# Four-layer graph attention network with per-destination edge softmax and normalisation

A Trainium2 kernel in raw Bass, and a series of changes to it. Each change is traced through the code, then its result is given.

For each layer a node phase projects all blocks of 128 nodes: PE transposes a block into `ps_z`, the result goes to `turned_in`, and PE multiplies it by the weights into one of four PSUM banks chosen by `bank`, closing with a bias matmul from `bias_rows`. Pool and DVE work on each projected block, counting `q_ready`, `q_taken`, `third` and `z_kept`, and SP writes the node table to DRAM. An edge phase then runs in chunks of `CT` tiles: Pool gathers source rows into `ring`, PE forms scores and sums, and DVE runs the softmax with forward and backward max scans. Buffers are heavily shared: `bias_in`, `bias_rest` and `turned_in` all lie in `ring` from `AREA` on. Counting semaphores order the engines, and `link` makes DVE or Pool wait for its own last instruction.

## The inputs

The reference program's inputs, by name, type and shape:

~~~text
x: float32 [3125, 64]
src: int32 [103125]
dst: int32 [103125]
L0_gnn_l0_Wl: float32 [64, 256]
L0_gnn_l0_bl: float32 [256]
L0_gnn_l0_Wr: float32 [64, 256]
L0_gnn_l0_br: float32 [256]
L0_gnn_l0_att: float32 [4, 64]
L0_gnn_l0_bias: float32 [256]
L0_gnn_l1_Wl: float32 [256, 256]
L0_gnn_l1_bl: float32 [256]
L0_gnn_l1_Wr: float32 [256, 256]
L0_gnn_l1_br: float32 [256]
L0_gnn_l1_att: float32 [4, 64]
L0_gnn_l1_bias: float32 [256]
L0_gnn_l2_Wl: float32 [256, 256]
L0_gnn_l2_bl: float32 [256]
L0_gnn_l2_Wr: float32 [256, 256]
L0_gnn_l2_br: float32 [256]
L0_gnn_l2_att: float32 [4, 64]
L0_gnn_l2_bias: float32 [256]
L0_gnn_l3_Wl: float32 [256, 64]
L0_gnn_l3_bl: float32 [64]
L0_gnn_l3_Wr: float32 [256, 64]
L0_gnn_l3_br: float32 [64]
L0_gnn_l3_att: float32 [1, 64]
L0_gnn_l3_bias: float32 [64]
L0_gnn_ln_w: float32 [64]
L0_gnn_ln_b: float32 [64]
~~~

## The kernel

This version passes the check below. Parts that the changes do not touch are left out, as marked.

~~~python
from contextlib import ExitStack
import concourse.bass as bass
from concourse import mybir
F32 = mybir.dt.float32
BF16 = mybir.dt.bfloat16
I32 = mybir.dt.int32
U8 = mybir.dt.uint8
ALU = mybir.AluOpType
ACT = mybir.ActivationFunctionType
AX = mybir.AxisListType
P = 128
CT = 32
GT = 4
NG = CT // GT
HMAX = 4
LAG = NG + 5
PACE = 2 * CT + 1
BIG = 2.0 ** 100
SLOPE_ATT = 0.2
SLOPE_OUT = 0.01
EPS = 1e-5
PARTS = 3
MG = 13
MS = 7
SV = 20
SP_ = 3
SA = 4
DST0 = 2
SRC0 = 10
TURN0 = 13
LIST0 = 15
def ceil_div(a, b):
    return -(-a // b)
def lin(c, a, b):
    i, k = c
    return a * k + b if i is None else i * (2 * a) + (a * k + b)
def shift(c, d):
    return (c[0], c[1] + d)
def program(nc, x, src, dst, layers, ln_w, ln_b, out):
    N, F = x.shape
    E = src.shape[0]
    NB = ceil_div(N, P)
    OT = ceil_div(E, P)
    NC = ceil_div(OT + NB - 1, CT)
    NC += NC % 2
    NT = NC * CT
    TG = ceil_div(NT, P)
    NL = len(layers)
    HS = [lay["att"].shape[0] for lay in layers]
    FS = [h * F for h in HS]
    FP = [max(f, P) for f in FS]
    WR = [FP[l] + HMAX for l in range(NL)]
    WS = [FS[l] + 2 * HS[l] for l in range(NL)]
    KI = [F] + FS[:-1]
    KC = [ceil_div(k, P) for k in KI]
    KP = [min(k, P) for k in KI]
    WROW, WSUM, FMAX = max(WR), max(WS), max(FS)
    AREA = NB * WROW
    EDIV = max(d for d in range(1, P + 1) if E % d == 0)
    EROW = E // EDIV
    LASTN = N - (NB - 1) * P
    NPAD = (OT + 1) * P - E
    W_DMAS = [0]
    for l in range(NL):
        W_DMAS.append(W_DMAS[-1] + 16 * (2 * KC[l] + HS[l]))
    W_DMAS = W_DMAS[1:]
    V_DMAS = 16 * 3
    NK = [f // P for f in FP]
    UNITS_BEFORE = [sum(NC * NG * NK[m] for m in range(l)) for l in range(NL)]
    STARTS = [NB * q // MG for q in range(MG + 1)]
    SELF = [NB * q // MS for q in range(MS + 1)]
    group_of = [q for q in range(MG) for _ in range(STARTS[q], STARTS[q + 1])]
    with ExitStack() as ctx:
        def sb(name, shape, dt=F32):
            return ctx.enter_context(nc.sbuf_tensor(name, shape, dt))
        def sem(name):
            return ctx.enter_context(nc.semaphore(name))
        def dram(name, shape, dt=F32):
            return nc.dram_tensor(name, shape, dt, kind="Internal").ap()
# ... lines 80 to 131 left out
        rescale = sb("rescale", [P, HMAX])
        bias_out = sb("bias_out", [P, FMAX])
        att_hi = sb("att_hi", [P, FMAX])
        att_lo = sb("att_lo", [P, FMAX])
        att_cols = sb("att_cols", [P, 2, 2 * CT - HMAX])
        node_mask = sb("node_mask", [P, NB])
        bias_part = sb("bias_part", [PARTS, 2, 2 * FMAX], BF16)
        bias_rows = sb("bias_rows", [PARTS, 2 * FMAX], BF16)
        ones_rows = sb("ones_rows", [PARTS, P], BF16)
        lnw = sb("lnw", [P, 2, F])
        tiny = sb("tiny", [P, 8])
        ps_z = ctx.enter_context(nc.psum_tensor("ps_z", [P, 3, 512], F32))
        ps_p = ctx.enter_context(nc.psum_tensor("ps_p", [P, 512], F32))
        ps_s = ctx.enter_context(nc.psum_tensor("ps_s", [P, 512], F32))
        ps_m = ctx.enter_context(nc.psum_tensor("ps_m", [P, 512], F32))
        ps_o = ctx.enter_context(nc.psum_tensor("ps_o", [P, 2, 512], F32))
        WIN = NC * (P + 2)
        SPARE = 2 * AREA + P
        assert SPARE + 4 * FMAX + 8 * NB * HMAX + 2 * (NT + 1) <= 2 * CT * WROW and AREA + NB * P + WIN <= SPARE
        spare = ring[:, SPARE:]
        weights = spare[:, 0:4 * FMAX].rearrange("p (k f) -> p k f", k=2)
        small = spare[:, 4 * FMAX:4 * FMAX + 8 * NB * HMAX].rearrange("p (k n) -> p k n", k=8)
        pads = weighted[0:1, 0, :, :].rearrange("o t f -> o (t f)")[:, 0:2 * NPAD].bitcast(I32).rearrange("o (k e) -> o k e", k=2)
        tmp = relu_z[:, :, :, :, :].rearrange("p a t k e -> p (a t k e)").rearrange("p (k f) -> p k f", f=FMAX)
        assert AREA + 4 * FMAX <= CT * WR[0] and max(WR) == WR[0] and (NC - 1) % 2 == 1
        bias_in, bias_rest = (ring[0:PARTS, AREA + k * 2 * FMAX:AREA + (k + 1) * 2 * FMAX] for k in range(2))
        PM_L, PM_F, PM_C, PM_B = P, 2 * P, 3 * P, 3 * P + 2
        PP_PROB, PP_MAX, PP_IOTA, PP_MERGE = 0, P, 2 * P, 3 * P
# ... lines 160 to 165 left out
        counts_sum = sem("counts_sum")
        runs_ready = sem("runs_ready")
        rows_in = sem("rows_in")
        keys_ready = sem("keys_ready")
# ... lines 170 to 177 left out
        key_ready = sem("key_ready")
        key_stored = sem("key_stored")
        blk_stored = sem("blk_stored")
        lists_ready = sem("lists_ready")
        pens_copied = sem("pens_copied")
        pens_ready = sem("pens_ready")
        x_room = sem("x_room")
        x_in = sem("x_in")
        att_room = sem("att_room")
        vectors_in = sem("vectors_in")
        weights_in = sem("weights_in")
        att_ready = sem("att_ready")
        bias_ready = sem("bias_ready")
        h_ready = sem("h_ready")
        turned = sem("turned")
        turned_out = sem("turned_out")
        projected = sem("projected")
        parted = sem("parted")
        second = sem("second")
        q_ready = sem("q_ready")
        rest_ready = sem("rest_ready")
        q_taken = sem("q_taken")
# ... lines 200 to 241 left out
        def area(which, width):
            o = which * AREA
            return ring[:, o:o + NB * width].rearrange("p (b f) -> p b f", b=NB)
        def turned_in(l):
            return ring[:, AREA:AREA + KC[l] * NB * P].rearrange("p (k n) -> p k n", k=KC[l])
        x_place = acc[:, :, 0:F]
        def layer_in(l, b, k):
            return x_place[:, b, :] if l == 0 else area(0, WR[l - 1])[:, b, k * P:k * P + KP[l]]
        def halves(n):
            return [(q, q * P, min((q + 1) * P, n)) for q in range(ceil_div(n, P))]
        def rest_of(b, n):
            return tmp[:, 2 + b % 6, 0:n]
        def bank(b):
            return (ps_o[:, 0, :], ps_o[:, 1, :], ps_s[:, :], ps_m[:, :])[b % 4]
        before_pens = pen_b[:, :, :].rearrange("p c e -> p (c e)").bitcast(F32)
        def prep(o, n, dt=F32):
            v = before_pens[:, o:o + n]
            return v if dt == F32 else v.bitcast(dt)
        TP = TG * P
# ... lines 261 to 290 left out
        def rows(l, x2, t, n):
            s = (x2 * CT + t) * WR[l]
            return ring[:, s:s + n * WR[l]].rearrange("p (t w) -> p t w", t=n)
        def slots(c, old, new):
            def due(g):
                if g < LAG - NG:
                    return (shift(c, -2), g + 2 * NG - LAG) if old else None
                return (shift(c, -1), g + NG - LAG) if new else None
            return [(g, due(g - 1), due(g), due(g + 1)) for g in range(NG)]
        DRAIN = LAG - 1
        def late(l, c, g):
            n = (c[1] - (l + 1) * NC) * NG + g + DRAIN
            return n if n >= 0 else None
# ... lines 304 to 311 left out
        def blocks_of(eng, l, c, t, n):
            _, v = nc.values_load_multi_w_load_instructions(
                block_row[0:1, bass.ds(local(l, c, CT, t + 1), n)], engines={eng.engine}, min_val=0, max_val=NB - 1,
                skip_runtime_bounds_check_because="a count of block ends not after the tile, of NB - 1 in all")
            return v
        def blocks_of_group(eng, l, c, g):
            _, v = nc.values_load_multi_w_load_instructions(
                block_bytes.bitcast(I32)[0:1, bass.ds(local(l, c, NG, g), 1)], engines={eng.engine}, min_val=0,
                max_val=(NB - 1) * 0x01010101,
                skip_runtime_bounds_check_because="four counts of block ends, one per byte, of NB - 1 in all")
            return [(v[0] >> 24 if k == GT - 1 else (v[0] >> 8 * k) & 255 if k else v[0] & 255)
                    .with_bounds(min_val=0, max_val=NB - 1) for k in range(GT)]
        def y_root(q):
            return tiny[:, 6:7] if q == 0 else small[:, 4, 0:NB]
        def par(c):
            return c[1] % 2
        def unit(l, c, g, j):
            return UNITS_BEFORE[l] + ((c[1] - l * NC) * NG + g) * NK[l] + j
        def local(l, c, a, b):
            return lin(shift(c, -l * NC), a, b)
        def at_least(eng, s, value):
            if not isinstance(value, int) or value > 0:
                eng.wait_ge(s, value)
        def broadcast(v, n=P):
            return v.rearrange("(o f) -> o f", o=1).partition_broadcast(n)[:, 0, :]
        @block.sync
        def _(sp):
# ... lines 339 to 353 left out
            def load_vectors(l):
                lay = layers[l]
                for q, name in enumerate(("bl", "br")):
                    sp.dma_start(bias_in[:, q * FS[l]:(q + 1) * FS[l]], broadcast(lay[name], PARTS)).then_inc(vectors_in, 16)
                sp.dma_start(att_hi[:, 0:FS[l]], broadcast(lay["att"].rearrange("h f -> (h f)"))).then_inc(vectors_in, 16)
            def load_weights(l):
                lay = layers[l]
# ... lines 361 to 371 left out
            def local_destinations(l, c, j):
                at_least(sp, oht_ready, lin(c, NG // 2, j - 1))
                sp.dma_start(locbc[:, j % 2, :],
                             loc_d[bass.ds(local(l, c, CT, j * 2 * GT), 2 * GT), :]
                             .rearrange("t e -> (t e)").rearrange("(o f) -> o f", o=1).partition_broadcast(P)[:, 0, :]
                             ).then_inc(loc_in[j % 2], 16)
# ... lines 378 to 403 left out
            for l in range(NL):
                if l > 0:
                    load_weights(l)
                for q in range(MG):
                    b0, b1 = STARTS[q], STARTS[q + 1]
                    sp.wait_ge(q_taken, l * NB + b1)
                    sp.dma_start(table[l][b0 * P:b1 * P, :].rearrange("(b p) f -> p b f", p=P),
                                 area(0, WR[l])[:, b0:b1, :]).then_inc(table_out, 16)
                sp.dma_start(bias_out[:, 0:FS[l]], broadcast(layers[l]["bias"])).then_inc(bias_ready, 16)
                if l == 0:
                    local_destinations(0, (None, 0), 0)
# ... lines 415 to 435 left out
        def _(pool):
            n = [0]
            def link(ins):
                n[0] += 1
                ins.then_inc(pool_own, 1)
                pool.wait_ge(pool_own, n[0])
# ... lines 442 to 454 left out
            pool.affine_select(out=ident[:, :], in_=ident[:, :], compare_op=ALU.not_equal, fill=1.0, base=0,
                               pattern=[[-1, P]], channel_multiplier=1)
            link(pool.affine_select(out=node_mask[:, :], in_=node_mask[:, :], compare_op=ALU.is_ge, fill=0.0,
                                    base=N - 1, pattern=[[-P, NB]], channel_multiplier=-1))
            pool.sem_inc(const_ready, 1)
            pool.wait_ge(edge_rows, 1)
            pool.indirect_dma_start(edge_row[0:NB - 1, :], None, dst.rearrange("(p e) -> p e", p=EDIV),
                                    bass.IndirectOffsetOnAxis(ap=full_i[0:NB - 1, 0:1], axis=0)).then_inc(edge_rows_in, 16)
            def gather(l, c, first):
# ... lines 464 to 466 left out
                for g in range(NG):
                    at_least(pool, prepared, lin(c, NG, g + 1 - 2 * NG))
                    pool.sem_inc(pool_go, 1)
                    for k in range(GT):
                        t = g * GT + k
                        at_least(pool, summed, lin(c, CT, t - PACE))
                        pool.indirect_dma_start(rows(l, x2, t, 1)[:, 0, :], None, table[l][:, :],
                                                bass.IndirectOffsetOnAxis(ap=src_e[:, local(l, c, CT, t):local(l, c, CT, t) + 1], axis=0)
                                                ).then_inc(gathered[x2 * NG + g], 16)
            def vectors(l):
                fs = FS[l]
                pool.wait_ge(vectors_in, V_DMAS * (l + 1))
                pool.tensor_scalar(att_lo[:, 0:fs], att_hi[:, 0:fs], SLOPE_ATT, None, ALU.mult)
                link(pool.tensor_copy(bias_part[:, 0, 0:2 * fs], bias_in[:, 0:2 * fs]))
                pool.tensor_scalar(att_hi[:, 0:fs], att_hi[:, 0:fs], 1.0 - SLOPE_ATT, None, ALU.mult)
                link(pool.tensor_tensor(bias_rest[:, 0:2 * fs], bias_in[:, 0:2 * fs], bias_part[:, 0, 0:2 * fs], ALU.subtract))
                link(pool.tensor_copy(bias_part[:, 1, 0:2 * fs], bias_rest[:, 0:2 * fs]))
                link(pool.tensor_tensor(bias_rest[:, 0:2 * fs], bias_rest[:, 0:2 * fs], bias_part[:, 1, 0:2 * fs], ALU.subtract))
                pool.tensor_scalar(bias_rest[:, 0:2 * fs], bias_rest[:, 0:2 * fs], ident[0:PARTS, 2:3], None, ALU.mult)
                link(pool.tensor_scalar(bias_part[:, 0, 0:2 * fs], bias_part[:, 0, 0:2 * fs], ident[0:PARTS, 0:1], None, ALU.mult))
                link(pool.tensor_scalar(bias_part[:, 1, 0:2 * fs], bias_part[:, 1, 0:2 * fs], ident[0:PARTS, 1:2], None, ALU.mult))
                link(pool.tensor_tensor(bias_part[:, 0, 0:2 * fs], bias_part[:, 0, 0:2 * fs], bias_part[:, 1, 0:2 * fs], ALU.add))
                link(pool.tensor_tensor(bias_rows[:, 0:2 * fs], bias_part[:, 0, 0:2 * fs], bias_rest[:, 0:2 * fs], ALU.add))
                pool.wait_ge(weights_in, W_DMAS[l])
                hh = HS[l]
                if hh < HMAX:
                    pool.memset(att_new[:, :, hh:HMAX], 0.0)
                link(pool.tensor_scalar(att_new[:, :, 0:hh], att_new[:, :, 0:hh], 1.0 - SLOPE_ATT, None, ALU.mult))
                pool.sem_inc(att_ready, 1)
            def list_rows():
                pool.wait_ge(padded, 16 * (4 + 2 * (E % P > 0)))
                pool.wait_ge(runs_ready, 1)
                for g in range(TG):
                    pool.indirect_dma_start(dst_r[:, g * P:(g + 1) * P], None, dst_d[:, :],
# ... lines 501 to 504 left out
            def node_phase(l):
                fs = FS[l]
                vectors(l)
                if l == 0:
# ... lines 509 to 512 left out
                for b in range(NB):
                    if l > 0 and b == STARTS[group_of[b]] and group_of[b] + 3 < MG:
                        merge(l - 1, group_of[b] + 3)
                    pool.wait_ge(parted, l * NB + b + 1)
                    if l * NB + b >= 2:
                        pool.wait_ge(q_taken, l * NB + b - 1)
                    pool.tensor_tensor(tmp[:, b % 2, 0:fs], area(0, WR[l])[:, b, 0:fs], att_lo[:, 0:fs],
                                       ALU.mult).then_inc(q_ready, 1)
                    if b >= 1:
                        third_part(l, b - 1)
                third_part(l, NB - 1)
            def third_part(l, b):
                fs = FS[l]
                pool.wait_ge(second, l * NB + b + 1)
                for q, f0, f1 in halves(fs):
                    ins = pool.tensor_tensor(xr_parts[2][q][:, b, 0:f1 - f0], rest_of(b, fs)[:, f0:f1],
                                             xr_parts[1][q][:, b, 0:f1 - f0], ALU.subtract)
                ins.then_inc(third, 1)
            def merge(l, q):
                hh = HS[l]
                if q == 0:
                    pool.wait_ge(table_again, 16 * (l + 1))
                    pool.wait_ge(merge_weights, l + 1)
                b0, b1 = STARTS[q], STARTS[q + 1]
                xs = area(0, WR[l])[:, b0:b1, 0:FS[l]].rearrange("p b (h f) -> p b h f", h=hh)
                w = small[:, 7, :].rearrange("p (b h) -> p b h", b=NB)[:, b0:b1, 0:hh]
                pool.tensor_tensor(xs, xs, w.unsqueeze(3).broadcast_to([P, b1 - b0, hh, F]), ALU.mult).then_inc(self_ready, 1)
            def late_weigh(l, c, g):
# ... lines 541 to 545 left out
                pool.tensor_tensor(weighted[:, g % 2, :, 0:hh * (F + 1)].rearrange("p t (h f) -> p t h f", h=hh)[:, :, :, 0:F],
                                   rows(l, par(c), g * GT, GT)[:, :, 0:FS[l]].rearrange("p t (h f) -> p t h f", h=hh),
                                   prob_e[:, par(c), g * GT:(g + 1) * GT, 0:hh].unsqueeze(3).broadcast_to([P, GT, hh, F]),
                                   ALU.mult).then_inc(prepared, 1)
# ... lines 550 to 564 left out
        def _(act):
# ... lines 566 to 575 left out
            def linear_part(l, c):
                act.activation(linear[:, :].rearrange("p (k g h) -> p k g h", k=GT, g=NG),
                               rows(l, par(c), 0, CT)[:, :, FP[l]:FP[l] + HMAX].rearrange("p (g k) h -> p k g h", k=GT),
                               ACT.Copy).then_inc(linear_ready, 1)
            def exponentials(l, c):
                act.wait_ge(sm_v, lin(c, SV, 19))
                act.activation(prob_t[:, :], shifted[:, :], ACT.Exp).then_inc(sm_a, 1)
                act.activation(rescale[:, :], carry_col[:, 2:], ACT.Exp).then_inc(sm_a, 1)
            def per_edge(l, c):
                act.wait_ge(sm_p, lin(c, SP_, 3))
                for d, o in ((prob_e, PP_PROB), (max_e, PP_MAX)):
                    act.activation(d[:, par(c), :, :].rearrange("p (g k) h -> p k g h", k=GT),
                                   ps_p[:, o:o + P].rearrange("p (k g h) -> p k g h", k=GT, g=NG),
                                   ACT.Copy).then_inc(sm_a, 1)
            def row_penalties(l, c):
                at_least(act, sm_v, lin(c, SV, 8 - SV))
                for d, v in ((heads_pen_f[:, :, 1:CT + 1], row_pen_f), (heads_pen_b[:, :, :], row_pen_b)):
                    ins = act.activation(d, v[:, bass.ds(local(l, c, 1, 0), 1), :].broadcast_to([1, HMAX, CT]), ACT.Copy)
                ins.then_inc(row_pen, 1)
# ... lines 595 to 620 left out
            def pen_copies():
                for j, (pen, c0, n) in enumerate(pen_parts):
                    act.wait_ge(pens_copied, j + 1)
                    act.activation(pen[:, c0:c0 + n, :], ps_z[:, j % 3, 0:n * P].rearrange("p (c e) -> p c e", c=n),
                                   ACT.Copy).then_inc(pens_ready, 1)
            for l in range(NL):
                for b in range(NB + 2):
# ... lines 628 to 639 left out
                    if b >= 2:
                        act.wait_ge(rest_ready, l * NB + b - 1)
                        for q, f0, f1 in halves(FS[l]):
                            ins = act.activation(xr_parts[1][q][:, b - 2, 0:f1 - f0], rest_of(b - 2, FS[l])[:, f0:f1], ACT.Copy)
                        ins.then_inc(second, 1)
                if l == 0:
# ... lines 646 to 652 left out
                act.wait_ge(root_go, q + 1)
                act.activation(y_root(q), v, ACT.Sqrt).then_inc(root_done, 1)
        @block.tensor
        def _(pe):
            pe.wait_ge(const_ready, 2)
            pe.wait_ge(ends_ready, 1)
            pe.matmul(ps_m[0:NB - 1, 0:1], ends[0:EDIV, :], ones[0:EDIV, 0:1], start=True, stop=True).then_inc(ends_sum, 1)
            pe.wait_ge(counts_ready, 1)
            pe.matmul(ps_s[:, 0:NB - 1], ones[0:NB - 1, :], diag[0:NB - 1, :], start=True, stop=True).then_inc(counts_sum, 1)
            pe.wait_ge(runs_ready, 1)
            def turn_list(g):
                if g == 0:
                    pe.wait_ge(keys_ready, 1)
                else:
                    pe.wait_ge(taken, g)
                for k, w in enumerate((loc_w, src_w)):
                    ins = pe.transpose(ps_z[:, 2, k * P:(k + 1) * P], w[:, g * P:(g + 1) * P], ident[:, :])
                ins.then_inc(prep_turned, 1)
            def z_tile(l, c, g, k, blk):
# ... lines 672 to 678 left out
                for q in range(nk):
                    pe.matmul(zk[q], rows(l, x2, t, 1)[:, 0, q * P:(q + 1) * P], ident[:, :],
                              is_transpose=True, start=(q == 0), stop=False)
                if g % 2 == 0 and k == 0:
                    pe.wait_ge(oht_ready, lin(c, NG // 2, g // 2 + 1))
                for q in range(nk):
# ... lines 685 to 703 left out
            def softmax(l, c, step):
                pe.wait_ge(sm_v, lin(c, SV, (3, 14, 20)[step]))
                if step == 0:
                    pe.transpose(ps_m[0:1, PM_L:PM_L + P], run_fwd[:, P - 1:P], ident[:, :])
                    ins = pe.transpose(ps_m[0:1, PM_F:PM_F + P], run_bwd[:, 0:1], ident[:, :])
                elif step == 1:
                    for q, v in enumerate((run_fwd[0:1, :], run_bwd[0:1, :])):
                        pe.matmul(ps_m[:, PM_C + q:PM_C + q + 1], v,
                                  ones[0:1, 0:1], start=True, stop=True)
                    ins = pe.matmul(ps_m[:, PM_B:PM_B + HMAX], first_hot[:, :], boundary[:, 1, :], start=True, stop=True)
                else:
                    pe.wait_ge(sm_a, lin(c, SA, 1))
                    at_least(pe, prepared, lin(c, NG, 0))
                    if late(l, c, 0) is not None:
                        pe.wait_ge(hot, l * DRAIN + late(l, c, 0))
                    pe.transpose(ps_p[:, PP_PROB:PP_PROB + P], prob_t[:, :], ident[:, :])
                    ins = pe.transpose(ps_p[:, PP_MAX:PP_MAX + P], max_last[:, :], ident[:, :])
                ins.then_inc(sm_p, 1)
# ... lines 722 to 730 left out
            def run_chunk(l):
                def run(c, scores, soft, plan):
                    for g, _, sums, _ in plan:
                        scores_of = (c, g - 1) if g > 0 and scores else (shift(c, -1), NG - 1) if g == 0 and soft else None
                        if scores:
                            blks = blocks_of_group(pe, l, c, g)
                        for k in range(GT):
                            if scores:
                                z_tile(l, c, g, k, blks[k])
                            if sums:
                                sum_tile(l, *sums, k)
                            if soft and g == 4 and k == 0:
                                softmax(l, shift(c, -1), 2)
                            if scores_of and k == 1:
                                scores_of_group(l, *scores_of)
                        if soft and 0 < g < SP_:
                            softmax(l, shift(c, -1), g - 1)
                return run
            def total(q):
                pe.wait_ge(stat_ready, q + 1)
                pe.matmul(ps_m[:, q:q + 1], ones[:, :], tiny[:, q:q + 1], start=True, stop=True).then_inc(stat_sum, 1)
            for l in range(NL):
                if l == 0:
                    pe.wait_ge(x_in, 32)
                pe.wait_ge(att_ready, l + 1)
                for b in range(NB + 1):
                    if b < NB:
                        if b == STARTS[group_of[b]]:
                            pe.wait_ge(h_ready, l * MG + group_of[b] + 1)
                        at_least(pe, turned_out, l * NB + b - 1 if b >= 2 else 0)
                        for k in range(KC[l]):
                            ins = pe.transpose(ps_z[0:KP[l], b % 2, k * P:(k + 1) * P],
                                               layer_in(l, b, k), ident[:, :])
                        ins.then_inc(turned, 1)
                    if b == 0:
                        continue
                    a = b - 1
                    pe.wait_ge(turned_out, l * NB + a + 1)
                    if a >= 4:
                        pe.wait_ge(z_kept, l * NB + a - 3)
                    z = bank(a)[:, 0:2 * FS[l]]
                    for k in range(KC[l]):
                        pe.matmul(z, turned_in(l)[0:KP[l], k, a * P:(a + 1) * P],
                                  weights[0:KP[l], k, 0:2 * FS[l]], start=(k == 0), stop=False)
                    pe.matmul(z, ones_rows[:, :], bias_rows[:, 0:2 * FS[l]], start=False, stop=True).then_inc(projected, 1)
                    if l == 0 and TURN0 <= a < TURN0 + TG:
                        turn_list(a - TURN0)
                if l == 0:
                    pe.wait_ge(taken, TG)
                    pe.wait_ge(lists_ready, 1)
                    for j, (pen, c0, n) in enumerate(pen_parts):
                        if j < 3:
                            pe.wait_ge(turned_out, NB)
                        else:
                            pe.wait_ge(pens_ready, j - 2)
                        pe.matmul(ps_z[:, j % 3, 0:n * P], copies,
# ... lines 787 to 791 left out
            total(0)
            total(1)
        @block.vector
        def _(dve):
            n = [0]
            def link(ins):
                n[0] += 1
                ins.then_inc(dve_own, 1)
                dve.wait_ge(dve_own, n[0])
            dve.memset(run_row[:, :, :], -BIG)
            dve.memset(heads_pen_f[:, :, :], -BIG)
            dve.memset(czero, 0.0)
            dve.memset(block_row[:, 0:1], 0)
            dve.memset(att_cols[:, :, :], 0.0).then_inc(att_room, 1)
            dve.memset(x_place[:, NB - 1:NB, :], 0.0).then_inc(x_room, 1)
            link(dve.memset(carry_b[:, :, :], -BIG))
            dve.sem_inc(h_ready, MG)
            dve.wait_ge(const_ready, 2)
            dve.tensor_scalar(block_edge[:, :], iota_row[:, 0:NB - 1], float(P), float(P), ALU.mult, ALU.add)
            dve.tensor_scalar(edge_col, iota_col[:, 0:1], float(P), float(P), ALU.mult, ALU.add)
            dve.wait_ge(dst_in, 16)
            link(dve.tensor_copy(row_endf[0:EDIV, :], row_end[0:EDIV, :]))
            link(dve.tensor_scalar(ends[0:EDIV, :], block_edge[0:EDIV, :], row_endf[0:EDIV, 0:1], None, ALU.is_gt))
            dve.sem_inc(ends_ready, 1)
            dve.wait_ge(ends_sum, 1)
            link(dve.tensor_scalar(full[0:NB - 1, :], ps_m[0:NB - 1, 0:1], float(EDIV - 1), None, ALU.min))
            link(dve.tensor_copy(full_i[0:NB - 1, :], full[0:NB - 1, :]))
            dve.sem_inc(edge_rows, 1)
            dve.memset(row_pen_b[:, :, :], -BIG)
            link(dve.memset(carry_pen_b[:, :, :], -BIG))
            dve.wait_ge(edge_rows_in, 16)
            link(dve.tensor_scalar(edge_lt[0:NB - 1, :], edge_row[0:NB - 1, :], edge_col[0:NB - 1, 0:1], None, ALU.is_lt))
            link(dve.tensor_reduce(part[0:NB - 1, :], edge_lt[0:NB - 1, :], AX.X, ALU.add))
            link(dve.tensor_scalar(count[0:NB - 1, :], full[0:NB - 1, :], float(EROW), part[0:NB - 1, 0:1], ALU.mult, ALU.add))
            link(dve.tensor_scalar(diag[0:NB - 1, :], ident[0:NB - 1, 0:NB - 1], count[0:NB - 1, 0:1], None, ALU.mult))
            dve.sem_inc(counts_ready, 1)
            dve.wait_ge(counts_sum, 1)
            link(dve.tensor_copy(cnt_all, ps_s[:, 0:NB - 1]))
            link(dve.tensor_copy(cint, cnt_all))
            link(dve.tensor_scalar(cint, cint, P.bit_length() - 1, None, ALU.arith_shift_right))
            link(dve.tensor_copy(cfloor, cint))
            link(dve.tensor_scalar(cmod, cfloor, float(P), None, ALU.mult))
            link(dve.tensor_tensor(cdelta, cnt_all, cmod, ALU.is_gt))
            link(dve.tensor_tensor_scan(cmod, cdelta, czero, 0.0, ALU.add, ALU.add))
            link(dve.tensor_tensor(cfloor, cfloor, cmod, ALU.add))
            link(dve.tensor_copy(ps_p[:, PP_IOTA:PP_IOTA + P], iota_row[:, :]))
            dve.tensor_scalar(copies, tile_of, iota_col[0:CT, 0:1], -BIG, ALU.is_equal, ALU.mult)
            ge3 = ge.rearrange("p (g b) -> p g b", g=TG)
            ged3 = ged.rearrange("p (g b) -> p g b", g=TG)
            def wide(v):
                return v.unsqueeze(1).broadcast_to([P, TG, NB - 1])
            link(dve.tensor_tensor(ge3, tile_no[:, :].unsqueeze(2).broadcast_to([P, TG, NB - 1]), wide(cfloor), ALU.is_ge))
            link(dve.tensor_tensor(ged3, ge3, wide(cdelta), ALU.mult))
            link(dve.tensor_reduce(blk_f, ge3, AX.X, ALU.add))
            link(dve.tensor_reduce(run_f, ged3, AX.X, ALU.add))
            link(dve.tensor_tensor(run_f, tile_no[:, :], run_f, ALU.subtract))
            link(dve.tensor_scalar(run_i, run_f, float(OT), None, ALU.min))
            dve.sem_inc(runs_ready, 1)
            link(dve.tensor_copy(blk_i, blk_f))
            link(dve.tensor_scalar(blk128, blk_f, float(P), None, ALU.mult))
# ... lines 852 to 863 left out
            def sources():
                dve.wait_ge(src_rows_in, 16 * TG)
                link(dve.tensor_copy(src_w, src_r))
                dve.sem_inc(keys_ready, 1)
            def take_list(g):
                dve.wait_ge(prep_turned, g + 1)
                dve.tensor_copy(loc_e[:, g * P:(g + 1) * P], ps_z[:, 2, 0:P])
                link(dve.tensor_copy(src_e[:, g * P:(g + 1) * P], ps_z[:, 2, P:2 * P]))
                dve.sem_inc(taken, 1)
            def penalty(o, v):
                return dve.tensor_scalar(o, v, -1.0, BIG, ALU.add, ALU.mult)
# ... lines 875 to 901 left out
            def node_phase(l):
# ... lines 903 to 912 left out
                def heads(v):
                    return v.rearrange("p (h f) -> p h f", h=hh)
                def linear_columns(b):
                    dve.wait_ge(q_ready, l * NB + b + 1)
                    if FP[l] > fs:
                        dve.wait_ge(z_kept, l * NB + b + 1)
                    dve.tensor_reduce(tab[:, b, FP[l]:FP[l] + hh], heads(tmp[:, b % 2, 0:fs]), AX.X, ALU.add).then_inc(q_taken, 1)
                for b in range(NB):
                    if l > 0 and b == STARTS[group_of[b]] and group_of[b] + 2 < MG:
                        merge(l - 1, group_of[b] + 2)
                    xr = bank(b)[:, fs:2 * fs]
                    dve.wait_ge(parted, l * NB + b + 1)
                    if b >= 6:
                        dve.wait_ge(third, l * NB + b - 5)
                    for q, f0, f1 in halves(fs):
                        ins = dve.tensor_tensor(rest_of(b, fs)[:, f0:f1], xr[:, f0:f1], xr_parts[0][q][:, b, 0:f1 - f0],
                                                ALU.subtract)
                    ins.then_inc(rest_ready, 1)
                    if FP[l] > fs:
                        dve.memset(tab[:, b, fs:WR[l]], 0.0)
                    dve.tensor_tensor(acc[:, b, 0:fs], tab[:, b, 0:fs], xr, ALU.add).then_inc(z_kept, 1)
                    if l > 0 or b >= 7:
                        due = [b - 1] if b >= 1 else []
                    else:
                        due = [2 * b - 8, 2 * b - 7] if b >= 4 else []
                    for a in due:
                        linear_columns(a)
                    if l == 0:
                        if b == DST0:
                            destinations()
                        elif b == SRC0:
                            sources()
                        elif TURN0 <= b < TURN0 + TG:
                            take_list(b - TURN0)
                        list_part(b)
                linear_columns(NB - 1)
                dve.wait_ge(q_taken, (l + 1) * NB)
                dve.tensor_copy(s_self[:, :, 0:hh], tab[:, :, FP[l]:FP[l] + hh]).then_inc(q_kept, 1)
            def self_scores(l, q):
                hh, fs = HS[l], FS[l]
                b0, b1 = SELF[q], SELF[q + 1]
                z = acc[:, b0:b1, 0:fs]
                part = weighted[:, 0, 0, 0:(b1 - b0) * hh].rearrange("p (b h) -> p b h", h=hh)
                if q == 0:
                    dve.wait_ge(z_kept, (l + 1) * NB)
                    dve.wait_ge(q_kept, l + 1)
                dve.scalar_tensor_tensor(out=z, in0=z, scalar=0.0,
                                         in1=att_hi[:, 0:fs].unsqueeze(1).broadcast_to([P, b1 - b0, fs]),
                                         op0=ALU.max, op1=ALU.mult).then_inc(self_scored, 1)
                dve.wait_ge(self_scored, l * MS + q + 1)
                dve.tensor_reduce(part, z.rearrange("p b (h f) -> p b h f", h=hh), AX.X, ALU.add).then_inc(self_summed, 1)
                dve.wait_ge(self_summed, l * MS + q + 1)
                dve.tensor_tensor(s_self[:, b0:b1, 0:hh], s_self[:, b0:b1, 0:hh], part, ALU.add)
                dve.memset(acc[:, b0:b1, :], 0.0).then_inc(acc_clear, 1)
            def one_hot_t(l, c, j):
                dve.wait_ge(loc_in[j % 2], lin(c, 32, 16 * (j // 2 + 1)))
                at_least(dve, z_ready, unit(l, c, 2 * j - 2, 0))
                dve.tensor_scalar(oht[:, j % 2, :], locbc[:, j % 2, :], iota_col[:, 0:1], None,
                                  ALU.is_equal).then_inc(oht_ready, 1)
            def softmax(l, c, step):
                def done(k):
                    dve.wait_ge(sm_v, lin(c, SV, k))
                hh = HS[l]
                cl = local(l, c, 1, 0)
                def of_chunk(v):
                    return v[:, bass.ds(cl, 1)]
                def flat(v):
                    return v.rearrange("p c e -> p (c e)")
                def by_tile(o):
                    return ps_m[0:1, o:o + P].rearrange("o (k g h) -> o h g k", k=GT, g=NG)
                def placed(v):
                    return v[0:1, :].rearrange("o (k g h) -> o h g k", k=GT, g=NG)
                def tiles(v, a, b):
                    return v[:, :, a:b].rearrange("o h (g k) -> o h g k", k=GT)
                if step == 0:
# ... lines 988 to 990 left out
                    dve.tensor_tensor_scan(run_fwd[:, :], flat(of_chunk(pen_f)), score[:, :], -BIG,
                                           ALU.add, ALU.max).then_inc(sm_v, 1)
                    dve.tensor_tensor_scan(run_bwd[:, ::-1], flat(of_chunk(pen_b)), score[:, ::-1],
                                           -BIG, ALU.add, ALU.max).then_inc(sm_v, 1)
                elif step == 1:
                    dve.wait_ge(sm_p, lin(c, SP_, 1))
# ... lines 997 to 1001 left out
                    dve.tensor_tensor_scan(run_row[:, :, :].rearrange("o h t -> o (h t)"),
                                           heads_pen_f[:, :, :].rearrange("o h t -> o (h t)"),
                                           run_in[:, :, :].rearrange("o h t -> o (h t)"), -BIG,
                                           ALU.add, ALU.max).then_inc(sm_v, 1)
                    done(6)
                    dve.tensor_tensor_scan(back_row[:, :, :].rearrange("o h t -> o (h t)")[:, ::-1],
                                           heads_pen_b[:, :, :].rearrange("o h t -> o (h t)")[:, ::-1],
                                           back_in[:, :, :].rearrange("o h t -> o (h t)")[:, ::-1], -BIG,
                                           ALU.add, ALU.max).then_inc(sm_v, 1)
                    done(7)
                    dve.tensor_tensor(placed(run_fwd), tiles(run_row, 0, CT),
# ... lines 1013 to 1018 left out
                    dve.tensor_tensor(boundary[:, 0, :], run_in[:, :, 0], back_row[:, :, 0],
                                      ALU.subtract).then_inc(sm_v, 1)
                    done(10)
                    dve.tensor_copy(placed(run_bwd), tiles(carry_b, 0, CT)).then_inc(sm_v, 1)
# ... lines 1023 to 1027 left out
                else:
# ... lines 1029 to 1031 left out
                    dve.tensor_tensor_scan(run_fwd[:, :], flat(of_chunk(pen_f)), score[:, :], carry_col[:, 0:1],
                                           ALU.add, ALU.max).then_inc(sm_v, 1)
                    dve.tensor_tensor_scan(run_bwd[:, ::-1], flat(of_chunk(pen_b)), score[:, ::-1],
                                           carry_col[:, 1:2], ALU.add, ALU.max).then_inc(sm_v, 1)
                    done(17)
                    dve.tensor_tensor(edge_max[:, :], run_fwd[:, :], run_bwd[:, :], ALU.max).then_inc(sm_v, 1)
                    done(18)
                    dve.tensor_tensor(shifted[:, :], score[:, :], edge_max[:, :], ALU.subtract).then_inc(sm_v, 1)
                    dve.scalar_tensor_tensor(out=max_last[:, ::-1], in0=flat(of_chunk(pen_b)), scalar=-1.0 / BIG,
                                             in1=edge_max[:, ::-1], op0=ALU.mult, op1=ALU.mult).then_inc(sm_v, 1)
# ... lines 1042 to 1068 left out
            def run_chunk(l):
                def run(c, scores, soft, plan):
                    for g, before, sums, ahead in plan:
                        if before and sums:
                            blks = blocks_of(dve, l, sums[0], sums[1] * GT - 1, GT)
                        elif sums:
                            blks = (None,) + blocks_of(dve, l, sums[0], sums[1] * GT, GT - 1)
                        elif before:
                            blks = blocks_of(dve, l, before[0], before[1] * GT + GT - 1, 1)
                        if scores and g == 0 and c[0] is None and c[1] == 0:
                            one_hot_t(l, c, 0)
                        if before:
                            flush(l, before[0], before[1] * GT + GT - 1, blks[0])
                        if soft and 0 < g <= SP_:
                            softmax(l, shift(c, -1), g - 1)
                        if c == (None, l * NC) and g < MS:
                            self_scores(l, g)
                        if sums:
                            if c == (None, l * NC + 1) and sums[1] == 0:
                                dve.wait_ge(acc_clear, (l + 1) * MS)
                            flush(l, sums[0], sums[1] * GT, blks[1])
                        if scores and g % 2 == 1:
                            one_hot_t(l, c, g // 2 + 1)
                        if ahead:
                            one_hot(l, *ahead)
                        if sums:
                            flush(l, sums[0], sums[1] * GT + 1, blks[2])
                        if ahead and late(l, *ahead) is None:
                            weigh(l, *ahead)
                        if sums:
                            flush(l, sums[0], sums[1] * GT + 2, blks[3])
                return run
            def merge_views(l):
                hh = HS[l]
                def v(k):
                    return small[:, k, :].rearrange("p (b h) -> p b h", b=NB)[:, :, 0:hh]
                w = ps_p[:, PP_MERGE:PP_MERGE + NB * HMAX].rearrange("p (b h) -> p b h", b=NB)[:, :, 0:hh]
                return hh, FS[l], v, w, acc[:, :, 0:hh * (F + 1)].rearrange("p b (h f) -> p b h f", h=hh)
            def merge_weights_of(l):
                hh, fs, v, w, sums = merge_views(l)
# ... lines 1109 to 1154 left out
            def over_nodes(v):
                return v.unsqueeze(1).broadcast_to([P, NB, F])
            def over_features(v):
                return v.unsqueeze(2).broadcast_to([P, NB, F])
            def total(q, v):
                link(dve.tensor_reduce(small[:, 0, 0:NB], v, AX.X, ALU.add))
                link(dve.tensor_tensor(small[:, 0, 0:NB], small[:, 0, 0:NB], node_mask[:, :], ALU.mult))
                link(dve.tensor_reduce(tiny[:, q:q + 1], small[:, 0, 0:NB], AX.X, ALU.add))
                dve.sem_inc(stat_ready, 1)
                dve.wait_ge(stat_sum, q + 1)
                link(dve.tensor_scalar(tiny[:, 2 + q:3 + q], ps_m[:, q:q + 1], 1.0 / (N * F), None, ALU.mult))
# ... lines 1166 to 1194 left out
LAYERS = 4
PART_NAMES = ["Wl", "bl", "Wr", "br", "att", "bias"]
def kernel(**inputs):
# ... lines 1198 to 1203 left out
    def given(name):
        a = np.ascontiguousarray(inputs[name])
        arrays[f"in_{name}"] = a
        return nc.dram_tensor(f"in_{name}", a.shape, mb.dt.from_np(a.dtype), kind="ExternalInput").ap()
# ... lines 1208 to 1210 left out
    out = nc.dram_tensor("out", x.shape, mb.dt.float32, kind="ExternalOutput").ap()
# ... lines 1212 to 1215 left out
~~~

## The check

Each version is built for the chip and then run in the instruction-level simulator with its race detector on. The run must end, and the outputs must be finite and agree with the reference within bounds. A version can fail by a data race (a PSUM bank conflict among them), a semaphore race, a deadlock, NaN or inf, wrong values, a read of memory that it has not written, or a refusal by the build. The simulator fills memory that was never written with NaN and refuses most reads of bytes that still belong to an earlier tile.

## Change 1, to the kernel above

~~~diff
--- before.py
+++ after.py
@@ -659,7 +659,6 @@
             pe.matmul(ps_m[0:NB - 1, 0:1], ends[0:EDIV, :], ones[0:EDIV, 0:1], start=True, stop=True).then_inc(ends_sum, 1)
             pe.wait_ge(counts_ready, 1)
             pe.matmul(ps_s[:, 0:NB - 1], ones[0:NB - 1, :], diag[0:NB - 1, :], start=True, stop=True).then_inc(counts_sum, 1)
-            pe.wait_ge(runs_ready, 1)
             def turn_list(g):
                 if g == 0:
                     pe.wait_ge(keys_ready, 1)
@@ -768,6 +767,8 @@
                     pe.wait_ge(turned_out, l * NB + a + 1)
                     if a >= 4:
                         pe.wait_ge(z_kept, l * NB + a - 3)
+                    if l == 0 and a == 2:
+                        pe.wait_ge(runs_ready, 1)
                     z = bank(a)[:, 0:2 * FS[l]]
                     for k in range(KC[l]):
                         pe.matmul(z, turned_in(l)[0:KP[l], k, a * P:(a + 1) * P],
~~~

The change removes PE's early wait on `runs_ready` and places the same wait in layer 0's projection loop, before the matmuls of block `a == 2`. Two things are to be checked: whether the count sums in `ps_s` are copied out before any projection matmul writes that bank, and whether nothing PE does for earlier blocks needs work that DVE finishes before `runs_ready`.

`bank(b)` sends blocks 0 and 1 to the two banks of `ps_o`, block 2 to `ps_s` and block 3 to `ps_m`. PE puts the count sums into `ps_s[:, 0:NB - 1]`, and DVE reads them with `link(dve.tensor_copy(cnt_all, ps_s[:, 0:NB - 1]))`. `link` holds DVE until that copy is complete, and `dve.sem_inc(runs_ready, 1)` comes later. The moved wait stands ahead of block 2's matmuls, so the bank is read before it is overwritten. Block 3's bank was read into `full` before `counts_ready`, which PE still awaits.

Blocks 0 and 1 wait for `x_in`, `att_ready`, `h_ready` and `turned_out`. DVE gives `h_ready` all 13 counts before `dve.wait_ge(const_ready, 2)`, and Pool finishes `bias_rows` under `link` before `att_ready`. On its way to `runs_ready` DVE waits for `const_ready`, `dst_in`, `ends_sum`, `edge_rows_in` and `counts_sum`. PE issues both sums ahead of the block loop, so the wait at block 2 closes no circle.

Verdict: it passes the check.

Result: the version passed the check.

## Change 2, to the kernel above

This one passes the check and is taken as given; a later change starts from it.

~~~diff
--- before.py
+++ after.py
@@ -138,6 +138,7 @@
         bias_part = sb("bias_part", [PARTS, 2, 2 * FMAX], BF16)
         bias_rows = sb("bias_rows", [PARTS, 2 * FMAX], BF16)
         ones_rows = sb("ones_rows", [PARTS, P], BF16)
+        part_from = sb("part_from", [PARTS, PARTS])
         lnw = sb("lnw", [P, 2, F])
         tiny = sb("tiny", [P, 8])
         ps_z = ctx.enter_context(nc.psum_tensor("ps_z", [P, 3, 512], F32))
@@ -184,6 +185,7 @@
         x_room = sem("x_room")
         x_in = sem("x_in")
         att_room = sem("att_room")
+        att_scaled = sem("att_scaled")
         vectors_in = sem("vectors_in")
         weights_in = sem("weights_in")
         att_ready = sem("att_ready")
~~~

## Change 3, on top of change 2

This one passes the check and is taken as given; later changes start from it.

~~~diff
--- before.py
+++ after.py
@@ -25,10 +25,11 @@
 SV = 20
 SP_ = 3
 SA = 4
-DST0 = 2
-SRC0 = 10
-TURN0 = 13
+DST0 = 4
+SRC0 = 12
+TURN0 = 15
 LIST0 = 15
+LATE0 = 6
 def ceil_div(a, b):
     return -(-a // b)
 def lin(c, a, b):
@@ -189,6 +190,7 @@
         vectors_in = sem("vectors_in")
         weights_in = sem("weights_in")
         att_ready = sem("att_ready")
+        biases_ready = sem("biases_ready")
         bias_ready = sem("bias_ready")
         h_ready = sem("h_ready")
         turned = sem("turned")
@@ -478,17 +480,7 @@
             def vectors(l):
                 fs = FS[l]
                 pool.wait_ge(vectors_in, V_DMAS * (l + 1))
-                pool.tensor_scalar(att_lo[:, 0:fs], att_hi[:, 0:fs], SLOPE_ATT, None, ALU.mult)
-                link(pool.tensor_copy(bias_part[:, 0, 0:2 * fs], bias_in[:, 0:2 * fs]))
-                pool.tensor_scalar(att_hi[:, 0:fs], att_hi[:, 0:fs], 1.0 - SLOPE_ATT, None, ALU.mult)
-                link(pool.tensor_tensor(bias_rest[:, 0:2 * fs], bias_in[:, 0:2 * fs], bias_part[:, 0, 0:2 * fs], ALU.subtract))
-                link(pool.tensor_copy(bias_part[:, 1, 0:2 * fs], bias_rest[:, 0:2 * fs]))
-                link(pool.tensor_tensor(bias_rest[:, 0:2 * fs], bias_rest[:, 0:2 * fs], bias_part[:, 1, 0:2 * fs], ALU.subtract))
-                pool.tensor_scalar(bias_rest[:, 0:2 * fs], bias_rest[:, 0:2 * fs], ident[0:PARTS, 2:3], None, ALU.mult)
-                link(pool.tensor_scalar(bias_part[:, 0, 0:2 * fs], bias_part[:, 0, 0:2 * fs], ident[0:PARTS, 0:1], None, ALU.mult))
-                link(pool.tensor_scalar(bias_part[:, 1, 0:2 * fs], bias_part[:, 1, 0:2 * fs], ident[0:PARTS, 1:2], None, ALU.mult))
-                link(pool.tensor_tensor(bias_part[:, 0, 0:2 * fs], bias_part[:, 0, 0:2 * fs], bias_part[:, 1, 0:2 * fs], ALU.add))
-                link(pool.tensor_tensor(bias_rows[:, 0:2 * fs], bias_part[:, 0, 0:2 * fs], bias_rest[:, 0:2 * fs], ALU.add))
+                link(pool.tensor_scalar(att_lo[:, 0:fs], att_hi[:, 0:fs], SLOPE_ATT, None, ALU.mult))
                 pool.wait_ge(weights_in, W_DMAS[l])
                 hh = HS[l]
                 if hh < HMAX:
@@ -523,6 +515,7 @@
                     if b >= 1:
                         third_part(l, b - 1)
                 third_part(l, NB - 1)
+                pool.tensor_scalar(att_hi[:, 0:fs], att_hi[:, 0:fs], 1.0 - SLOPE_ATT, None, ALU.mult).then_inc(att_scaled, 1)
             def third_part(l, b):
                 fs = FS[l]
                 pool.wait_ge(second, l * NB + b + 1)
@@ -770,6 +763,8 @@
                     pe.wait_ge(turned_out, l * NB + a + 1)
                     if a >= 4:
                         pe.wait_ge(z_kept, l * NB + a - 3)
+                    if l == 0 and a == 2:
+                        pe.wait_ge(runs_ready, 1)
                     z = bank(a)[:, 0:2 * FS[l]]
                     for k in range(KC[l]):
                         pe.matmul(z, turned_in(l)[0:KP[l], k, a * P:(a + 1) * P],
@@ -800,6 +795,16 @@
                 n[0] += 1
                 ins.then_inc(dve_own, 1)
                 dve.wait_ge(dve_own, n[0])
+            def split_biases(l, r):
+                n = 2 * FS[l]
+                v = (bias_in[:, 0:n], bias_rest[:, 0:n], bias_rows[:, 0:n])
+                if r == 0:
+                    dve.wait_ge(vectors_in, V_DMAS * (l + 1))
+                link(dve.tensor_copy(bias_part[:, 0, 0:n], v[r]))
+                link(dve.scalar_tensor_tensor(out=v[r + 1], in0=bias_part[:, 0, 0:n], scalar=part_from[:, r + 1:r + 2],
+                                              in1=v[r], op0=ALU.mult, op1=ALU.add))
+                if r == PARTS - 2:
+                    dve.sem_inc(biases_ready, 1)
             dve.memset(run_row[:, :, :], -BIG)
             dve.memset(heads_pen_f[:, :, :], -BIG)
             dve.memset(czero, 0.0)
@@ -811,6 +816,8 @@
             dve.wait_ge(const_ready, 2)
             dve.tensor_scalar(block_edge[:, :], iota_row[:, 0:NB - 1], float(P), float(P), ALU.mult, ALU.add)
             dve.tensor_scalar(edge_col, iota_col[:, 0:1], float(P), float(P), ALU.mult, ALU.add)
+            for r in range(1, PARTS):
+                dve.tensor_scalar(part_from[:, r:r + 1], iota_col[0:PARTS, 0:1], float(r), -1.0, ALU.is_ge, ALU.mult)
             dve.wait_ge(dst_in, 16)
             link(dve.tensor_copy(row_endf[0:EDIV, :], row_end[0:EDIV, :]))
             link(dve.tensor_scalar(ends[0:EDIV, :], block_edge[0:EDIV, :], row_endf[0:EDIV, 0:1], None, ALU.is_gt))
@@ -827,6 +834,8 @@
             link(dve.tensor_scalar(count[0:NB - 1, :], full[0:NB - 1, :], float(EROW), part[0:NB - 1, 0:1], ALU.mult, ALU.add))
             link(dve.tensor_scalar(diag[0:NB - 1, :], ident[0:NB - 1, 0:NB - 1], count[0:NB - 1, 0:1], None, ALU.mult))
             dve.sem_inc(counts_ready, 1)
+            for r in range(PARTS - 1):
+                split_biases(0, r)
             dve.wait_ge(counts_sum, 1)
             link(dve.tensor_copy(cnt_all, ps_s[:, 0:NB - 1]))
             link(dve.tensor_copy(cint, cnt_all))
@@ -933,10 +942,10 @@
                     if FP[l] > fs:
                         dve.memset(tab[:, b, fs:WR[l]], 0.0)
                     dve.tensor_tensor(acc[:, b, 0:fs], tab[:, b, 0:fs], xr, ALU.add).then_inc(z_kept, 1)
-                    if l > 0 or b >= 7:
-                        due = [b - 1] if b >= 1 else []
+                    if l > 0 or 2 * (b - LATE0) + 1 > b - 1:
+                        due = range(max(0, b - 1), b)
                     else:
-                        due = [2 * b - 8, 2 * b - 7] if b >= 4 else []
+                        due = range(max(0, 2 * (b - LATE0)), max(0, 2 * (b - LATE0) + 2))
                     for a in due:
                         linear_columns(a)
                     if l == 0:
@@ -958,6 +967,7 @@
                 if q == 0:
                     dve.wait_ge(z_kept, (l + 1) * NB)
                     dve.wait_ge(q_kept, l + 1)
+                    dve.wait_ge(att_scaled, l + 1)
                 dve.scalar_tensor_tensor(out=z, in0=z, scalar=0.0,
                                          in1=att_hi[:, 0:fs].unsqueeze(1).broadcast_to([P, b1 - b0, fs]),
                                          op0=ALU.max, op1=ALU.mult).then_inc(self_scored, 1)
@@ -1085,6 +1095,8 @@
                             softmax(l, shift(c, -1), g - 1)
                         if c == (None, l * NC) and g < MS:
                             self_scores(l, g)
+                        if c == (None, (l + 1) * NC + 1) and l < NL - 1 and 1 <= g < PARTS:
+                            split_biases(l + 1, g - 1)
                         if sums:
                             if c == (None, l * NC + 1) and sums[1] == 0:
                                 dve.wait_ge(acc_clear, (l + 1) * MS)
~~~

## Change 4, on top of change 3

~~~diff
--- before.py
+++ after.py
@@ -29,7 +29,7 @@
 SRC0 = 12
 TURN0 = 15
 LIST0 = 15
-LATE0 = 6
+LATE0 = 7
 def ceil_div(a, b):
     return -(-a // b)
 def lin(c, a, b):
@@ -654,7 +654,6 @@
             pe.matmul(ps_m[0:NB - 1, 0:1], ends[0:EDIV, :], ones[0:EDIV, 0:1], start=True, stop=True).then_inc(ends_sum, 1)
             pe.wait_ge(counts_ready, 1)
             pe.matmul(ps_s[:, 0:NB - 1], ones[0:NB - 1, :], diag[0:NB - 1, :], start=True, stop=True).then_inc(counts_sum, 1)
-            pe.wait_ge(runs_ready, 1)
             def turn_list(g):
                 if g == 0:
                     pe.wait_ge(keys_ready, 1)
@@ -769,6 +768,8 @@
                     for k in range(KC[l]):
                         pe.matmul(z, turned_in(l)[0:KP[l], k, a * P:(a + 1) * P],
                                   weights[0:KP[l], k, 0:2 * FS[l]], start=(k == 0), stop=False)
+                    if a == 0:
+                        pe.wait_ge(biases_ready, l + 1)
                     pe.matmul(z, ones_rows[:, :], bias_rows[:, 0:2 * FS[l]], start=False, stop=True).then_inc(projected, 1)
                     if l == 0 and TURN0 <= a < TURN0 + TG:
                         turn_list(a - TURN0)
@@ -942,7 +943,7 @@
                     if FP[l] > fs:
                         dve.memset(tab[:, b, fs:WR[l]], 0.0)
                     dve.tensor_tensor(acc[:, b, 0:fs], tab[:, b, 0:fs], xr, ALU.add).then_inc(z_kept, 1)
-                    if l > 0 or 2 * (b - LATE0) + 1 > b - 1:
+                    if l > 0 or 2 * (b - LATE0) + 1 >= b - 1:
                         due = range(max(0, b - 1), b)
                     else:
                         due = range(max(0, 2 * (b - LATE0)), max(0, 2 * (b - LATE0) + 2))
~~~

The change drops PE's early `runs_ready` wait, adds a `biases_ready` wait before block 0's bias matmul, sets `LATE0` to 7 and loosens the `due` comparison. Two things are to be checked: whether `bias_in` and `bias_rest` are fully used before `turned_in` data lands on them, and whether `due` covers each block once, early enough for the `third` waits.

`bias_in` and `turned_in(0)` both start at column `AREA` of `ring`, so block 0's turned columns share bytes with `bias_in` on partitions 0 to 2. DVE reads `bias_in` in `split_biases(0, 0)`, after `dve.sem_inc(counts_ready, 1)`. Before block 0's transpose PE waits for `counts_ready`, `x_in`, `att_ready` and `h_ready`; DVE gives the first and last before the split, and DMA and Pool give the others. The new `biases_ready` wait stands after `pe.wait_ge(turned_out, l * NB + a + 1)` and after the matmuls that read `turned_in`, so the overwrite is over by then. The Trainium skill's page on the big picture says engines synchronize only through semaphores; none orders this overwrite behind DVE's read. That is a data race on `ring`.

`due` holds two more faults. With `LATE0 = 7` no `linear_columns` runs before `b == 7`, where DVE waits for `third` 2, while Pool needs `q_taken` 1 before `third_part(0, 1)`. At `b == 12` the `>=` yields only block 11, skipping block 10. Both lie many blocks behind block 0's turn.

Verdict: it fails with a data race.

Result: the version failed with a data race.

~~~text
RaceCondition: Single-core race (core 0)
WRITE(ring) without proper synchronization with prior op READ(ring) which is DVE instruction #23, but this WRITE is only synchronized with DVE instructions through #21.
Prior Instruction I-128737 : DVE TensorScalarPtr wait:S[dve_own]>=11 out=[dt.float32@ring_set+7012:[[16640, 3], [1, 512]]] in=[dt.bfloat16@bias_part_set:[[1024, 3], [1, 512]], dt.float32@part_from_set+1:[[3, 3], [1, 1]], dt.float32@ring_set+6500:[[16640, 3], [1, 512]]] op0=AluOpType.mult reverse0=False op1=AluOpType.add reverse1=False apply_transpose=False is_tensor_scalar_addr=False is_scalar_tensor_tensor=True is_tensor_tensor_scan=False negate_second_output=False  update:S[dve_own]++1
[cut]
~~~

## Change 5, on top of change 3

~~~diff
--- before.py
+++ after.py
@@ -654,7 +654,6 @@
             pe.matmul(ps_m[0:NB - 1, 0:1], ends[0:EDIV, :], ones[0:EDIV, 0:1], start=True, stop=True).then_inc(ends_sum, 1)
             pe.wait_ge(counts_ready, 1)
             pe.matmul(ps_s[:, 0:NB - 1], ones[0:NB - 1, :], diag[0:NB - 1, :], start=True, stop=True).then_inc(counts_sum, 1)
-            pe.wait_ge(runs_ready, 1)
             def turn_list(g):
                 if g == 0:
                     pe.wait_ge(keys_ready, 1)
@@ -748,6 +747,7 @@
                 if l == 0:
                     pe.wait_ge(x_in, 32)
                 pe.wait_ge(att_ready, l + 1)
+                pe.wait_ge(biases_ready, l + 1)
                 for b in range(NB + 1):
                     if b < NB:
                         if b == STARTS[group_of[b]]:
~~~

The change removes PE's early wait on `runs_ready` and makes PE wait on `biases_ready` before the first transpose of each layer. Two things are to be checked: whether `split_biases` is done with `bias_in` and `bias_rest` before `turned_in` data is written over them, and whether the counts in `ps_s` are read before the projection of block 2 writes that bank.

`bias_in` and `bias_rest` lie in `ring` from `AREA` on, where `turned_in` also starts. `split_biases` reads `bias_in` at `r == 0` and `bias_rest` at `r == 1`, waits through `link` for each instruction, and gives one `biases_ready` count at `r == PARTS - 2`, which is 1. Layer 0 is split before `dve.wait_ge(counts_sum, 1)` and needs from PE only `ends_sum`, issued earlier. Each next layer is split in chunk `(l + 1) * NC + 1`, slots 1 and 2. PE waits for count `l + 1` before the transposes whose `turned` counts precede any `turned_in` data, so both buffers are finished with.

DVE copies `ps_s[:, 0:NB - 1]` into `cnt_all` under `link` and reaches `dve.sem_inc(runs_ready, 1)` afterwards. The version it starts from holds a second `pe.wait_ge(runs_ready, 1)` at `l == 0 and a == 2`, ahead of the matmuls that `bank(2)` sends to `ps_s`. Blocks 0 and 1 use `ps_o`, and block 3's `ps_m` was read into `full` before `counts_ready`. No earlier projection touches the counts.

Verdict: it passes the check.

Result: the version passed the check.

## Change 6, on top of change 3

~~~diff
--- before.py
+++ after.py
@@ -654,7 +654,6 @@
             pe.matmul(ps_m[0:NB - 1, 0:1], ends[0:EDIV, :], ones[0:EDIV, 0:1], start=True, stop=True).then_inc(ends_sum, 1)
             pe.wait_ge(counts_ready, 1)
             pe.matmul(ps_s[:, 0:NB - 1], ones[0:NB - 1, :], diag[0:NB - 1, :], start=True, stop=True).then_inc(counts_sum, 1)
-            pe.wait_ge(runs_ready, 1)
             def turn_list(g):
                 if g == 0:
                     pe.wait_ge(keys_ready, 1)
@@ -748,6 +747,7 @@
                 if l == 0:
                     pe.wait_ge(x_in, 32)
                 pe.wait_ge(att_ready, l + 1)
+                pe.wait_ge(biases_ready, l + 1)
                 for b in range(NB + 1):
                     if b < NB:
                         if b == STARTS[group_of[b]]:
@@ -769,6 +769,8 @@
                     for k in range(KC[l]):
                         pe.matmul(z, turned_in(l)[0:KP[l], k, a * P:(a + 1) * P],
                                   weights[0:KP[l], k, 0:2 * FS[l]], start=(k == 0), stop=False)
+                    if a == 0:
+                        pe.wait_ge(biases_ready, l + 1)
                     pe.matmul(z, ones_rows[:, :], bias_rows[:, 0:2 * FS[l]], start=False, stop=True).then_inc(projected, 1)
                     if l == 0 and TURN0 <= a < TURN0 + TG:
                         turn_list(a - TURN0)
~~~

The change removes PE's early `runs_ready` wait and adds two `biases_ready` waits per layer, one before the block loop and one before block 0's bias matmul. Two things are to be checked: whether DVE can reach each `biases_ready` increment without the PE work behind those waits, and whether `ps_s` and the bytes of `bias_in` are free before projection work overwrites them.

In layer 0 DVE's waits on other engines and DMAs ahead of its `biases_ready` count are `const_ready`, `dst_in`, `ends_sum`, `edge_rows_in` and `vectors_in` at 48. Only `ends_sum` comes from PE, which issues that matmul ahead of the layer loop. Pool waits for the same `V_DMAS * (l + 1)` before giving `att_ready`, and PE passes `att_ready` one line before the first new wait, so the vectors do not hang on blocked work. A later layer's split runs in `run_chunk(l)`, chunk `(l + 1) * NC + 1`, slots 1 and 2, while PE's waits for it belong to trip `l + 1`. The wait at `a == 0` asks for the same count, which is already met.

`turned_in` starts at `AREA` in `ring`, as `bias_in` does. The first new wait precedes every transpose of its layer, and `link` completes the split's reads before the count. `ps_s` is copied to `cnt_all` under `link` before `runs_ready`, which PE still awaits at `l == 0 and a == 2`, ahead of the block that `bank` sends there. Both places are free when overwritten.

Verdict: it passes the check.

Result: the version passed the check.
